# A change to a kernel

A Trainium2 kernel in Tile for eight cores. Each change is traced through the code before it is run; then its result is given, and at the end why.

## The reference

~~~python
import numpy as np
import jax
import jax.numpy as jnp
def _softmax(x, axis=-1):
    return jax.nn.softmax(x, axis=axis)
def _gelu(x):
    return jax.nn.gelu(x, approximate=True)
def _silu(x):
    return jax.nn.silu(x)
def _sigmoid(x):
    return jax.nn.sigmoid(x)
def _layernorm(x, axis=-1, eps=1e-05):
    m = jnp.mean(x, axis=axis, keepdims=True)
    v = jnp.var(x, axis=axis, keepdims=True)
    return (x - m) / jnp.sqrt(v + eps)
def _scatter_add(tgt, idx, src, axis=0):
    return tgt.at[idx].add(src)
def _segment_sum(src, seg, n):
    return jax.ops.segment_sum(src, seg, n)
kernel_name = 'mk_rec_standalone_d1_rec_r8_f1486a'
def setup_float32(seed: int=0):
    np.random.seed(seed)
    _w = jnp.asarray
    def _rec_inputs():
        import jax
        import jax.numpy as jnp
        _rk = jax.random.key(0)
        r_feature = -0.0002422 + 0.999987 * jax.random.normal(jax.random.fold_in(_rk, 1), (2048, 200, 64), jnp.float32)
        return r_feature
    r_feature = _rec_inputs()
    def _L0_rec_setup():
        import jax, jax.numpy as jnp
        import numpy as np
        B, F, E = (256, 200, 64)
        key = jax.random.key(0)
        k1, k2 = jax.random.split(key)
        feature = jax.random.normal(k1, (B, F, E), dtype=jnp.float32)
        weight = 0.01 * jax.random.normal(k2, (F, E, E), dtype=jnp.float32)
        return {'feature': feature, 'weight': weight}
    _L0_rec_all = _L0_rec_setup()
    _L0_rec_in = {k: v for k, v in _L0_rec_all.items() if k in ('weight',)}
    del _L0_rec_all
    return {'r_feature': r_feature, 'L0_rec_weight': _L0_rec_in['weight']}
def reference_float32(r_feature, L0_rec_weight):
    import jax
    import jax.numpy as jnp
    def _L0_rec_ref(feature, weight):
        import jax, jax.numpy as jnp
        import numpy as np
        B, F, E = (256, 200, 64)
        bilinear = jnp.einsum('bie,ied->bid', feature, weight)
        out = jnp.einsum('bid,bjd->bij', bilinear, feature)
        return out
    y = _L0_rec_ref(r_feature, L0_rec_weight)
    return y
_drawn_inputs = setup_float32
def setup_float32(seed=0):
    import zlib
    import numpy as np
    out = dict(_drawn_inputs(seed))
    spreads = {}
    factors = {}
    for name, (base, spread) in spreads.items():
        noise = np.random.default_rng([zlib.crc32(name.encode()), seed]).standard_normal(out[name].shape)
        drawn = base * np.exp(spread * noise) if base else spread * noise
        out[name] = jnp.asarray(drawn.astype(out[name].dtype))
    for name, factor in factors.items():
        out[name] = (out[name] * factor).astype(out[name].dtype)
    return out
def setup_inputs():
    return {k: jnp.asarray(v).astype(jnp.bfloat16) for k, v in setup_float32(0).items()}
def reference(**inputs):
    out = reference_float32(**{k: v.astype(jnp.float32) for k, v in inputs.items()})
    return jax.tree.map(lambda v: v.astype(jnp.bfloat16), out)
~~~

## The kernel

This version passes the check below.

~~~python
import concourse.bass as bass
from concourse import mybir
from concourse.libnrt import (
    PhysicalAddress,
    get_dma_mask_from_physical,
    logical_to_physical_core_id,
)
BF16 = mybir.dt.bfloat16
F32 = mybir.dt.float32
B, F, E = 2048, 200, 64
NM = F // 2
NS = 7
PB = 4
OWN = 32
NR = (B - OWN) // (NS * PB)
PIECES = [4] + [8] * 8 + [4]
NPART = 4
PM = NM // NPART
D = 4
NENG = 8
NF = 3
NT = 2
NO = 4
GR = [7, 6, 6, 6]
CREDIT_INC = 2
assert sum(PIECES) == NR
def input_shard_spec():
    return {}
def low_bits(mask, n):
    out = 0
    for b in range(16):
        if mask >> b & 1 and n:
            out |= 1 << b
            n -= 1
    assert n == 0
    return out
def row_chunks(c, parts):
    out = []
    for part in range(parts):
        lo, hi = part * NM // parts, (part + 1) * NM // parts
        n = -(-(hi - lo) // (512 // c))
        out += [(lo + (hi - lo) * x // n, lo + (hi - lo) * (x + 1) // n, part) for x in range(n)]
    return out
def kernel(tc, ins, outs):
    nc = tc.nc
    f, w, out = ins["r_feature"], ins["L0_rec_weight"], outs[0]
    sp, pe, act, dve, gps = nc.sync, nc.tensor, nc.scalar, nc.vector, nc.gpsimd
    engs = [(act, act.copy), (dve, dve.tensor_copy)]
    with tc.sbuf_pool(name="sb", bufs=1) as pool, tc.psum_pool(name="ps", bufs=1) as pp:
        recv = [pool.tile([NM, NS, PB * 2 * F], BF16, name=f"recv{i}") for i in range(D)]
        ident = pool.tile([128, 128], BF16, name="ident")
        w2 = pool.tile([128, NM, 128], BF16, name="w2")
        fb = [pool.tile([128, 25, 128], BF16, name=f"fb{i}") for i in range(NF)]
        tb = [pool.tile([128, 32, NM], BF16, name=f"tb{i}") for i in range(NT)]
        gb = [pool.tile([128, 2, 32, NM], BF16, name=f"gb{i}") for i in range(NT)]
        ob = [pool.tile([NM, PB * 2 * F], BF16, name=f"ob{i}") for i in range(NO)]
        tp = [pp.tile([128, 8, 128], BF16, name=f"tp{i}") for i in range(2)]
        gp = [pp.tile([128, 512], F32, name=f"gp{i}") for i in range(2)]
        op = [pp.tile([128, 2, 512], F32, name=f"op{i}") for i in range(2)]
        credit = [tc.alloc_semaphore(f"credit{i}") for i in range(D)]
        sent = [tc.alloc_semaphore(f"sent{i}") for i in range(NO)]
        fld = [tc.alloc_semaphore(f"fld{i}") for i in range(NF)]
        wld = [tc.alloc_semaphore(f"wld{i}") for i in range(NPART)]
        wdup = tc.alloc_semaphore("wdup")
        inig = tc.alloc_semaphore("inig")
        pT = tc.alloc_semaphore("pT")
        eT = [tc.alloc_semaphore("eTa"), tc.alloc_semaphore("eTv")]
        pG = [tc.alloc_semaphore("pG0"), tc.alloc_semaphore("pG1")]
        eG = [tc.alloc_semaphore("eGa"), tc.alloc_semaphore("eGv")]
        pO = tc.alloc_semaphore("pO")
        eO = [tc.alloc_semaphore("eOa"), tc.alloc_semaphore("eOv")]
        pid = nc.partition_id()
        def w_load(part, h):
            ms = slice(part * PM, (part + 1) * PM)
            src = w[:, :, :].rearrange("(m h) e d -> h e m d", h=2)
            return act.dma_start(out=w2[64 * h : 64 * h + 64, ms, 0:64], in_=src[h, :, ms, :])
        def w_dup(part):
            ms = slice(part * PM, (part + 1) * PM)
            return dve.tensor_copy(out=w2[:, ms, 64:128], in_=w2[:, ms, 0:64])
        def mm_T(s, c, g):
            x0 = sum(GR[:g])
            for x in range(GR[g]):
                last = pe.transpose(tp[g % 2][:, x, 0 : 4 * c], fb[s % NF][0 : 4 * c, x0 + x, :], ident[0 : 4 * c, 0 : 4 * c])
            return last
        def ev_T(s, c, g):
            x0 = sum(GR[:g])
            dst = tb[s % NT][:, 0:c, :].rearrange("p b (g x) -> p (b g) x", g=4)[:, :, x0 : x0 + GR[g]]
            return engs[g % 2][1](out=dst, in_=tp[g % 2][:, 0 : GR[g], 0 : 4 * c].rearrange("p x c -> p c x"))
        def mm_G(s, c, m0, m1, h):
            for m in range(m0, m1):
                last = pe.matmul(
                    gp[h][:, (m - m0) * c : (m - m0 + 1) * c],
                    lhsT=w2[64 * h : 64 * h + 64, m, :],
                    rhs=tb[s % NT][64 * h : 64 * h + 64, 0:c, m],
                    start=True, stop=True,
                )
            return last
        def ev_G(s, c, m0, m1, h):
            src = gp[h][:, 0 : (m1 - m0) * c].rearrange("p (m b) -> p b m", b=c)
            return engs[h][1](out=gb[s % NT][:, h, 0:c, m0:m1], in_=src)
        def mm_O(s, z, m0, m1):
            for x in range(2):
                b = 2 * z + x
                for h in range(2):
                    for j in range(2):
                        last = pe.matmul(
                            op[z % 2][0 : m1 - m0, j, x * F + h * NM : x * F + (h + 1) * NM],
                            lhsT=gb[s % NT][64 * j : 64 * j + 64, h, b, m0:m1],
                            rhs=tb[s % NT][64 * j : 64 * j + 64, b, :],
                            start=True, stop=True,
                        )
            return last
        def ev_O(v, z, n):
            zz = z % 2
            dst = ob[v % NO][0:n, 2 * F * 2 * zz : 2 * F * 2 * (zz + 1)].rearrange("p (q j) -> p j q", j=2)
            return engs[zz][1](out=dst, in_=op[zz][0:n, :, 0 : 2 * F])
        steps = []
        u0 = 0
        for s, n in enumerate(PIECES):
            steps.append((s, PB * n, u0, NPART if s == 0 else 1))
            u0 += n
        sends = []
        for s, c, u0, parts in steps:
            for part in range(parts):
                for x in range(c // PB):
                    sends.append((u0 + x, part * NM // parts, (part + 1) * NM // parts))
        def senders(arr0, arr):
            fr = f[OWN:B, :, :].rearrange("(u q b) (g r) e -> u q b g (r e)", q=NS, b=PB, g=4)
            q = nc.s_assert_within(pid - 1, 0, NS - 1, skip_runtime_bounds_check_because="only cores 1 to 7 run this branch")
            def load(s, c, u0):
                if s >= NF:
                    sp.wait_ge(pT, 4 * (s - NF + 1))
                sp.dma_start(
                    out=fb[s % NF][0 : 4 * c, :, :],
                    in_=fr[u0 : u0 + c // PB, bass.ds(q, 1), :, :, :],
                ).then_inc(fld[s % NF], 16)
            load(*steps[0][:3])
            for part in range(NPART):
                for h in range(2):
                    w_load(part, h).then_inc(wld[part], 16)
            for one in steps[1:]:
                load(*one[:3])
            gps.memset(ident[:], 0.0).then_inc(inig, 1)
            gps.wait_ge(inig, 1)
            gps.affine_select(
                out=ident[:], in_=ident[:], compare_op=mybir.AluOpType.not_equal, fill=1.0,
                base=0, pattern=[[-1, 128]], channel_multiplier=1,
            ).then_inc(inig, 1)
            chunks = {s: row_chunks(c, parts) for s, c, _, parts in steps}
            g_done = {}
            o_done = {}
            n_g = n_o = 0
            for s, c, _, parts in steps:
                for x in range(len(chunks[s])):
                    n_g += 1
                    g_done[s, x] = n_g
                for part in range(parts):
                    for z in range(c // 2):
                        n_o += 1
                        o_done[s, part, z] = n_o
            def last_o(s):
                _, c, _, parts = steps[s]
                return o_done[s, parts - 1, c // 2 - 1]
            def pe_T(s, c):
                pe.wait_ge(fld[s % NF], 16 * (s // NF + 1))
                for g in range(4):
                    n = 4 * s + g
                    if n >= 2:
                        pe.wait_ge(eT[g % 2], (n - 2) // 2 + 1)
                    mm_T(s, c, g).then_inc(pT, 1)
            def pe_G(s, c, x):
                m0, m1, part = chunks[s][x]
                n = g_done[s, x]
                if x == 0:
                    for e in eT:
                        pe.wait_ge(e, 2 * s + 2)
                if s == 0:
                    pe.wait_ge(wdup, part + 1)
                for h in range(2):
                    if n >= 2:
                        pe.wait_ge(eG[h], n - 1)
                    mm_G(s, c, m0, m1, h).then_inc(pG[h], 1)
            def pe_O(s, part, parts, z):
                n = o_done[s, part, z]
                if n >= 3:
                    pe.wait_ge(eO[z % 2], (n - 3) // 2 + 1)
                mm_O(s, z, part * NM // parts, (part + 1) * NM // parts).then_inc(pO, 1)
            def last_chunk(s, part):
                return max(x for x, one in enumerate(chunks[s]) if one[2] == part)
            def step_pe(s, c, parts):
                for part in range(parts):
                    for x, one in enumerate(chunks[s]):
                        if one[2] == part:
                            pe_G(s, c, x)
                    for h in range(2):
                        pe.wait_ge(eG[h], g_done[s, last_chunk(s, part)])
                    for z in range(c // 2):
                        pe_O(s, part, parts, z)
            pe.wait_ge(inig, 2)
            pe_T(0, steps[0][1])
            for s, c, _, parts in steps:
                step_pe(s, c, parts)
                if s + 1 < len(steps):
                    pe_T(s + 1, steps[s + 1][1])
            def do_T(s, c):
                for g in range(4):
                    eng = engs[g % 2][0]
                    eng.wait_ge(pT, 4 * s + g + 1)
                    if g < 2 and s >= NT:
                        eng.wait_ge(pO, last_o(s - NT))
                    ev_T(s, c, g).then_inc(eT[g % 2], 1)
            def step_ev(s, c, parts):
                v = sum(1 for one in sends if one[0] < steps[s][2]) + (
                    0 if s == 0 else 0
                )
                for part in range(parts):
                    if s == 0:
                        dve.wait_ge(wld[part], 32)
                        w_dup(part).then_inc(wdup, 1)
                    for x, (m0, m1, p) in enumerate(chunks[s]):
                        if p != part:
                            continue
                        for h in range(2):
                            engs[h][0].wait_ge(pG[h], g_done[s, x])
                            if s >= NT and x == 0:
                                engs[h][0].wait_ge(pO, last_o(s - NT))
                            ev_G(s, c, m0, m1, h).then_inc(eG[h], 1)
                    m0, m1 = part * NM // parts, (part + 1) * NM // parts
                    for z in range(c // 2):
                        eng = engs[z % 2][0]
                        eng.wait_ge(pO, o_done[s, part, z])
                        if v >= NO:
                            eng.wait_ge(sent[v % NO], NENG * (v // NO))
                        ev_O(v, z, m1 - m0).then_inc(eO[z % 2], 1)
                        if z % 2:
                            v += 1
            do_T(0, steps[0][1])
            for s, c, _, parts in steps:
                step_ev(s, c, parts)
                if s + 1 < len(steps):
                    do_T(s + 1, steps[s + 1][1])
            for arm in gps.switch_core_id(n=128):
                rank = arm.logical % 8
                if rank == 0:
                    continue
                home = logical_to_physical_core_id(arm.logical - rank, arm.node_id_4)
                to = PhysicalAddress.from_phys(home, node_id=arm.node_id_4)
                mask = low_bits(get_dma_mask_from_physical(int(arm) % 128, home), NENG)
                for v, (u, m0, m1) in enumerate(sends):
                    for e in eO:
                        gps.wait_ge(e, v + 1)
                    if u >= D:
                        gps.wait_ge(credit[u % D], CREDIT_INC * (u // D))
                    sem = arr[u % D] if m1 == NM else arr0[m0 // PM][u]
                    gps.remote_dma(
                        recv[u % D][m0:m1, rank - 1, :],
                        ob[v % NO][0 : m1 - m0, :],
                        remote_sem=sem, local_sem=sent[v % NO],
                        pid=to.pnc, routing_id=to.rid, dma_engine_mask=mask,
                    )
                for x in range(NO):
                    gps.wait_ge(sent[x], NENG * len(range(x, len(sends), NO)))
        def gather(cc, s0, s1):
            rows = out[:, :, :].rearrange("b (m h) j -> m b (h j)", h=2)
            c = OWN // 2
            for s in range(2):
                sp.dma_start(
                    out=fb[s][0 : 4 * c, :, :],
                    in_=f[s * c : (s + 1) * c, :, :].rearrange("b (g r) e -> (b g) (r e)", g=4),
                )
            for part in range(NPART):
                for h in range(2):
                    w_load(part, h)
            gps.memset(ident[:], 0.0)
            gps.affine_select(
                out=ident[:], in_=ident[:], compare_op=mybir.AluOpType.not_equal, fill=1.0,
                base=0, pattern=[[-1, 128]], channel_multiplier=1,
            )
            def own(s, part, parts):
                m0, m1 = part * NM // parts, (part + 1) * NM // parts
                if part == 0:
                    for g in range(4):
                        mm_T(s, c, g)
                        ev_T(s, c, g)
                if s == 0:
                    w_dup(part)
                for a, b, p in row_chunks(c, parts):
                    if p == part:
                        for h in range(2):
                            mm_G(s, c, a, b, h)
                            ev_G(s, c, a, b, h)
                for x in range(c // PB):
                    v = x
                    for z in (2 * x, 2 * x + 1):
                        mm_O(s, z, m0, m1)
                        ev_O(v, z, m1 - m0)
                    b0 = s * c + x * PB
                    sp.dma_start(
                        out=rows[m0:m1, b0 : b0 + PB, :],
                        in_=ob[v % NO][0 : m1 - m0, :].rearrange("p (b q) -> p b q", b=PB),
                    )
            def theirs(u, sem, inc, m0, m1):
                slot = recv[u % D]
                cc.wait_inc(sem, inc, acquire=[slot[m0:m1, :, :]])
                b0 = OWN + u * NS * PB
                cut = m0 + (m1 - m0) // 16 * 16 if m1 - m0 > 32 else m1
                for lo, hi in ((m0, cut), (cut, m1)):
                    if lo < hi:
                        sp.dma_start(
                            out=rows[lo:hi, b0 : b0 + NS * PB, :],
                            in_=slot[lo:hi, :, :].rearrange("p s (b q) -> p (s b) q", b=PB),
                        )
            n0 = PIECES[0]
            for part in range(NPART):
                own(0, part, NPART)
                for u in range(n0):
                    sem = s1[u % D] if part == NPART - 1 else s0[part][u]
                    theirs(u, sem, NS * NENG, part * PM, (part + 1) * PM)
            own(1, 0, 1)
            for u in range(NR):
                if u >= n0:
                    theirs(u, s1[u % D], NS * NENG, 0, NM)
                if u + D < NR:
                    x = gps.remote_sem_update_broadcast(credit[u % D], release=[recv[u % D][:]])
                    assert x.ins.remote_sem_inc() == 8 * CREDIT_INC
            with tc.tile_critical(name="credits"):
                for i in range(D):
                    gps.wait_ge(credit[i], CREDIT_INC * len(range(i, NR - D, D)))
        n0 = PIECES[0]
        with tc.collective(
            replica_groups=[list(range(8))], shared_outs=[r[:] for r in recv], sems=D + (NPART - 1) * n0
        ) as cc:
            s1 = cc.sems[0:D]
            s0 = [[cc.sems[D + p * n0 + u] for u in range(n0)] for p in range(NPART - 1)]
            cc.wait_entry_barrier(synchronizes=[])
            with tc.If(pid == 0) as cond:
                with tc.manual_schedule(engines={mybir.EngineType.SP, mybir.EngineType.Pool}):
                    gather(cc, s0, s1)
            with cond.Else():
                with tc.tile_critical(name="senders"):
                    senders([[x.sem for x in y] for y in s0], [x.sem for x in s1])
~~~

## The check

Each version is built for the chip and then run in the instruction-level simulator with its race detector on. The run must end, and the outputs must be finite and agree with the reference within bounds. A version can fail by a data race, a semaphore race, a deadlock, NaN or inf, wrong values, a read of memory that it has not written, or a refusal by the build. The simulator fills memory that was never written with NaN and refuses most reads of bytes that still belong to an earlier tile. Tile gives a tile its slot at its first write; tiles of one tag take their slots in the order in which the code first writes them, while other ready work may be reordered; a deadlock over slots is found when the kernel is built.

## Change 1, to the kernel above

~~~diff
--- before.py
+++ after.py
@@ -11,19 +11,22 @@
 NM = F // 2
 NS = 7
 PB = 4
-OWN = 32
-NR = (B - OWN) // (NS * PB)
-PIECES = [4] + [8] * 8 + [4]
+C0 = 8
+NQ, QB = 4, 2
+C1 = 24
+B0 = 8 * C0
+BASE = 8 * (C0 + C1)
+R0, R1 = C0 // PB, (C0 + C1) // PB
+NR = R1 + (B - BASE) // (NS * PB)
+C = 32
 NPART = 4
 PM = NM // NPART
 D = 4
 NENG = 8
 NF = 3
 NT = 2
-NO = 4
-GR = [7, 6, 6, 6]
+NO = 6
 CREDIT_INC = 2
-assert sum(PIECES) == NR
 def input_shard_spec():
     return {}
 def low_bits(mask, n):
@@ -34,13 +37,12 @@
             n -= 1
     assert n == 0
     return out
-def row_chunks(c, parts):
-    out = []
-    for part in range(parts):
-        lo, hi = part * NM // parts, (part + 1) * NM // parts
-        n = -(-(hi - lo) // (512 // c))
-        out += [(lo + (hi - lo) * x // n, lo + (hi - lo) * (x + 1) // n, part) for x in range(n)]
-    return out
+def t_groups(c):
+    n = max(2, -(-25 // (1024 // (4 * c))))
+    return [(25 * x // n, 25 * (x + 1) // n) for x in range(n)]
+def row_chunks(c):
+    n = -(-NM // (512 // c))
+    return [(NM * x // n, NM * (x + 1) // n) for x in range(n)]
 def kernel(tc, ins, outs):
     nc = tc.nc
     f, w, out = ins["r_feature"], ins["L0_rec_weight"], outs[0]
@@ -49,196 +51,80 @@
     with tc.sbuf_pool(name="sb", bufs=1) as pool, tc.psum_pool(name="ps", bufs=1) as pp:
         recv = [pool.tile([NM, NS, PB * 2 * F], BF16, name=f"recv{i}") for i in range(D)]
         ident = pool.tile([128, 128], BF16, name="ident")
-        w2 = pool.tile([128, NM, 128], BF16, name="w2")
+        warm = pool.tile([1, 8], BF16, name="warm")
+        w2 = [pool.tile([128, PM, 128], BF16, name=f"w2_{i}") for i in range(NPART)]
         fb = [pool.tile([128, 25, 128], BF16, name=f"fb{i}") for i in range(NF)]
         tb = [pool.tile([128, 32, NM], BF16, name=f"tb{i}") for i in range(NT)]
         gb = [pool.tile([128, 2, 32, NM], BF16, name=f"gb{i}") for i in range(NT)]
+        gq = [pool.tile([128, 2, C0, 32], BF16, name=f"gq{i}") for i in range(2)]
         ob = [pool.tile([NM, PB * 2 * F], BF16, name=f"ob{i}") for i in range(NO)]
-        tp = [pp.tile([128, 8, 128], BF16, name=f"tp{i}") for i in range(2)]
+        oq = [pool.tile([128, QB * 2 * F], BF16, name=f"oq{i}") for i in range(NPART)]
+        tp = [pp.tile([128, 1024], BF16, name=f"tp{i}") for i in range(2)]
         gp = [pp.tile([128, 512], F32, name=f"gp{i}") for i in range(2)]
         op = [pp.tile([128, 2, 512], F32, name=f"op{i}") for i in range(2)]
-        credit = [tc.alloc_semaphore(f"credit{i}") for i in range(D)]
         sent = [tc.alloc_semaphore(f"sent{i}") for i in range(NO)]
-        fld = [tc.alloc_semaphore(f"fld{i}") for i in range(NF)]
-        wld = [tc.alloc_semaphore(f"wld{i}") for i in range(NPART)]
-        wdup = tc.alloc_semaphore("wdup")
-        inig = tc.alloc_semaphore("inig")
-        pT = tc.alloc_semaphore("pT")
-        eT = [tc.alloc_semaphore("eTa"), tc.alloc_semaphore("eTv")]
-        pG = [tc.alloc_semaphore("pG0"), tc.alloc_semaphore("pG1")]
-        eG = [tc.alloc_semaphore("eGa"), tc.alloc_semaphore("eGv")]
-        pO = tc.alloc_semaphore("pO")
-        eO = [tc.alloc_semaphore("eOa"), tc.alloc_semaphore("eOv")]
-        pid = nc.partition_id()
-        def w_load(part, h):
-            ms = slice(part * PM, (part + 1) * PM)
+        sentq = tc.alloc_semaphore("sentq")
+        def w_load(part, h, eng=sp):
             src = w[:, :, :].rearrange("(m h) e d -> h e m d", h=2)
-            return act.dma_start(out=w2[64 * h : 64 * h + 64, ms, 0:64], in_=src[h, :, ms, :])
+            return eng.dma_start(
+                out=w2[part][64 * h : 64 * h + 64, :, 0:64], in_=src[h, :, part * PM : (part + 1) * PM, :]
+            )
         def w_dup(part):
-            ms = slice(part * PM, (part + 1) * PM)
-            return dve.tensor_copy(out=w2[:, ms, 64:128], in_=w2[:, ms, 0:64])
-        def mm_T(s, c, g):
-            x0 = sum(GR[:g])
-            for x in range(GR[g]):
-                last = pe.transpose(tp[g % 2][:, x, 0 : 4 * c], fb[s % NF][0 : 4 * c, x0 + x, :], ident[0 : 4 * c, 0 : 4 * c])
+            return dve.tensor_copy(out=w2[part][:, :, 64:128], in_=w2[part][:, :, 0:64])
+        def mm_T(s, c, n, x0, x1):
+            for x in range(x0, x1):
+                last = pe.transpose(
+                    tp[n % 2][:, (x - x0) * 4 * c : (x - x0 + 1) * 4 * c], fb[s % NF][0 : 4 * c, x, :], ident[0 : 4 * c, 0 : 4 * c]
+                )
             return last
-        def ev_T(s, c, g):
-            x0 = sum(GR[:g])
-            dst = tb[s % NT][:, 0:c, :].rearrange("p b (g x) -> p (b g) x", g=4)[:, :, x0 : x0 + GR[g]]
-            return engs[g % 2][1](out=dst, in_=tp[g % 2][:, 0 : GR[g], 0 : 4 * c].rearrange("p x c -> p c x"))
+        def ev_T(s, c, n, x0, x1):
+            dst = tb[s % NT][:, 0:c, :].rearrange("p b (g x) -> p (b g) x", g=4)[:, :, x0:x1]
+            src = tp[n % 2][:, 0 : (x1 - x0) * 4 * c].rearrange("p (x c) -> p c x", c=4 * c)
+            return engs[n % 2][1](out=dst, in_=src)
         def mm_G(s, c, m0, m1, h):
             for m in range(m0, m1):
                 last = pe.matmul(
                     gp[h][:, (m - m0) * c : (m - m0 + 1) * c],
-                    lhsT=w2[64 * h : 64 * h + 64, m, :],
+                    lhsT=w2[m // PM][64 * h : 64 * h + 64, m % PM, :],
                     rhs=tb[s % NT][64 * h : 64 * h + 64, 0:c, m],
                     start=True, stop=True,
                 )
             return last
-        def ev_G(s, c, m0, m1, h):
+        def ev_G(c, m0, m1, h, dst):
             src = gp[h][:, 0 : (m1 - m0) * c].rearrange("p (m b) -> p b m", b=c)
-            return engs[h][1](out=gb[s % NT][:, h, 0:c, m0:m1], in_=src)
-        def mm_O(s, z, m0, m1):
+            return engs[h][1](out=dst, in_=src)
+        def mm_O(s, z):
             for x in range(2):
                 b = 2 * z + x
                 for h in range(2):
                     for j in range(2):
                         last = pe.matmul(
-                            op[z % 2][0 : m1 - m0, j, x * F + h * NM : x * F + (h + 1) * NM],
-                            lhsT=gb[s % NT][64 * j : 64 * j + 64, h, b, m0:m1],
+                            op[z % 2][0:NM, j, x * F + h * NM : x * F + (h + 1) * NM],
+                            lhsT=gb[s % NT][64 * j : 64 * j + 64, h, b, :],
                             rhs=tb[s % NT][64 * j : 64 * j + 64, b, :],
                             start=True, stop=True,
                         )
             return last
+        def mm_Q(part):
+            for x in range(QB):
+                for h in range(2):
+                    for j in range(2):
+                        for k in range(NQ):
+                            last = pe.matmul(
+                                op[part % 2][32 * k : 32 * k + 32, j, x * F + h * NM : x * F + (h + 1) * NM],
+                                lhsT=gq[part % 2][64 * j : 64 * j + 64, h, QB * k + x, :],
+                                rhs=tb[0][64 * j : 64 * j + 64, QB * k + x, :],
+                                start=True, stop=True,
+                            )
+            return last
+        def ev_Q(part, x):
+            dst = oq[part][:, 2 * F * x : 2 * F * (x + 1)].rearrange("p (q j) -> p j q", j=2)
+            return engs[x][1](out=dst, in_=op[part % 2][:, :, x * F : (x + 1) * F])
         def ev_O(v, z, n):
             zz = z % 2
-            dst = ob[v % NO][0:n, 2 * F * 2 * zz : 2 * F * 2 * (zz + 1)].rearrange("p (q j) -> p j q", j=2)
+            dst = ob[v % NO][0:n, 4 * F * zz : 4 * F * (zz + 1)].rearrange("p (q j) -> p j q", j=2)
             return engs[zz][1](out=dst, in_=op[zz][0:n, :, 0 : 2 * F])
-        steps = []
-        u0 = 0
-        for s, n in enumerate(PIECES):
-            steps.append((s, PB * n, u0, NPART if s == 0 else 1))
-            u0 += n
-        sends = []
-        for s, c, u0, parts in steps:
-            for part in range(parts):
-                for x in range(c // PB):
-                    sends.append((u0 + x, part * NM // parts, (part + 1) * NM // parts))
-        def senders(arr0, arr):
-            fr = f[OWN:B, :, :].rearrange("(u q b) (g r) e -> u q b g (r e)", q=NS, b=PB, g=4)
-            q = nc.s_assert_within(pid - 1, 0, NS - 1, skip_runtime_bounds_check_because="only cores 1 to 7 run this branch")
-            def load(s, c, u0):
-                if s >= NF:
-                    sp.wait_ge(pT, 4 * (s - NF + 1))
-                sp.dma_start(
-                    out=fb[s % NF][0 : 4 * c, :, :],
-                    in_=fr[u0 : u0 + c // PB, bass.ds(q, 1), :, :, :],
-                ).then_inc(fld[s % NF], 16)
-            load(*steps[0][:3])
-            for part in range(NPART):
-                for h in range(2):
-                    w_load(part, h).then_inc(wld[part], 16)
-            for one in steps[1:]:
-                load(*one[:3])
-            gps.memset(ident[:], 0.0).then_inc(inig, 1)
-            gps.wait_ge(inig, 1)
-            gps.affine_select(
-                out=ident[:], in_=ident[:], compare_op=mybir.AluOpType.not_equal, fill=1.0,
-                base=0, pattern=[[-1, 128]], channel_multiplier=1,
-            ).then_inc(inig, 1)
-            chunks = {s: row_chunks(c, parts) for s, c, _, parts in steps}
-            g_done = {}
-            o_done = {}
-            n_g = n_o = 0
-            for s, c, _, parts in steps:
-                for x in range(len(chunks[s])):
-                    n_g += 1
-                    g_done[s, x] = n_g
-                for part in range(parts):
-                    for z in range(c // 2):
-                        n_o += 1
-                        o_done[s, part, z] = n_o
-            def last_o(s):
-                _, c, _, parts = steps[s]
-                return o_done[s, parts - 1, c // 2 - 1]
-            def pe_T(s, c):
-                pe.wait_ge(fld[s % NF], 16 * (s // NF + 1))
-                for g in range(4):
-                    n = 4 * s + g
-                    if n >= 2:
-                        pe.wait_ge(eT[g % 2], (n - 2) // 2 + 1)
-                    mm_T(s, c, g).then_inc(pT, 1)
-            def pe_G(s, c, x):
-                m0, m1, part = chunks[s][x]
-                n = g_done[s, x]
-                if x == 0:
-                    for e in eT:
-                        pe.wait_ge(e, 2 * s + 2)
-                if s == 0:
-                    pe.wait_ge(wdup, part + 1)
-                for h in range(2):
-                    if n >= 2:
-                        pe.wait_ge(eG[h], n - 1)
-                    mm_G(s, c, m0, m1, h).then_inc(pG[h], 1)
-            def pe_O(s, part, parts, z):
-                n = o_done[s, part, z]
-                if n >= 3:
-                    pe.wait_ge(eO[z % 2], (n - 3) // 2 + 1)
-                mm_O(s, z, part * NM // parts, (part + 1) * NM // parts).then_inc(pO, 1)
-            def last_chunk(s, part):
-                return max(x for x, one in enumerate(chunks[s]) if one[2] == part)
-            def step_pe(s, c, parts):
-                for part in range(parts):
-                    for x, one in enumerate(chunks[s]):
-                        if one[2] == part:
-                            pe_G(s, c, x)
-                    for h in range(2):
-                        pe.wait_ge(eG[h], g_done[s, last_chunk(s, part)])
-                    for z in range(c // 2):
-                        pe_O(s, part, parts, z)
-            pe.wait_ge(inig, 2)
-            pe_T(0, steps[0][1])
-            for s, c, _, parts in steps:
-                step_pe(s, c, parts)
-                if s + 1 < len(steps):
-                    pe_T(s + 1, steps[s + 1][1])
-            def do_T(s, c):
-                for g in range(4):
-                    eng = engs[g % 2][0]
-                    eng.wait_ge(pT, 4 * s + g + 1)
-                    if g < 2 and s >= NT:
-                        eng.wait_ge(pO, last_o(s - NT))
-                    ev_T(s, c, g).then_inc(eT[g % 2], 1)
-            def step_ev(s, c, parts):
-                v = sum(1 for one in sends if one[0] < steps[s][2]) + (
-                    0 if s == 0 else 0
-                )
-                for part in range(parts):
-                    if s == 0:
-                        dve.wait_ge(wld[part], 32)
-                        w_dup(part).then_inc(wdup, 1)
-                    for x, (m0, m1, p) in enumerate(chunks[s]):
-                        if p != part:
-                            continue
-                        for h in range(2):
-                            engs[h][0].wait_ge(pG[h], g_done[s, x])
-                            if s >= NT and x == 0:
-                                engs[h][0].wait_ge(pO, last_o(s - NT))
-                            ev_G(s, c, m0, m1, h).then_inc(eG[h], 1)
-                    m0, m1 = part * NM // parts, (part + 1) * NM // parts
-                    for z in range(c // 2):
-                        eng = engs[z % 2][0]
-                        eng.wait_ge(pO, o_done[s, part, z])
-                        if v >= NO:
-                            eng.wait_ge(sent[v % NO], NENG * (v // NO))
-                        ev_O(v, z, m1 - m0).then_inc(eO[z % 2], 1)
-                        if z % 2:
-                            v += 1
-            do_T(0, steps[0][1])
-            for s, c, _, parts in steps:
-                step_ev(s, c, parts)
-                if s + 1 < len(steps):
-                    do_T(s + 1, steps[s + 1][1])
+        def arms():
             for arm in gps.switch_core_id(n=128):
                 rank = arm.logical % 8
                 if rank == 0:
@@ -246,96 +132,301 @@
                 home = logical_to_physical_core_id(arm.logical - rank, arm.node_id_4)
                 to = PhysicalAddress.from_phys(home, node_id=arm.node_id_4)
                 mask = low_bits(get_dma_mask_from_physical(int(arm) % 128, home), NENG)
-                for v, (u, m0, m1) in enumerate(sends):
-                    for e in eO:
-                        gps.wait_ge(e, v + 1)
-                    if u >= D:
-                        gps.wait_ge(credit[u % D], CREDIT_INC * (u // D))
-                    sem = arr[u % D] if m1 == NM else arr0[m0 // PM][u]
+                def send(to_ap, from_ap, sem, local):
                     gps.remote_dma(
-                        recv[u % D][m0:m1, rank - 1, :],
-                        ob[v % NO][0 : m1 - m0, :],
-                        remote_sem=sem, local_sem=sent[v % NO],
+                        to_ap, from_ap, remote_sem=sem, local_sem=local,
                         pid=to.pnc, routing_id=to.rid, dma_engine_mask=mask,
                     )
-                for x in range(NO):
-                    gps.wait_ge(sent[x], NENG * len(range(x, len(sends), NO)))
-        def gather(cc, s0, s1):
-            rows = out[:, :, :].rearrange("b (m h) j -> m b (h j)", h=2)
-            c = OWN // 2
-            for s in range(2):
+                gps.remote_dma_hostgen_rebase()
+                yield rank, send
+        def piece(rank, send, u, arr, credit):
+            v = u - R0
+            if u >= D:
+                gps.wait_ge(credit[u % D], CREDIT_INC * (u // D))
+            send(recv[u % D][:, rank - 1, :], ob[v % NO][0:NM, :], arr[u % D], sent[v % NO])
+        one_fld = [tc.alloc_semaphore(f"fa{i}") for i in range(2)]
+        wld = [tc.alloc_semaphore(f"wld{i}") for i in range(NPART)]
+        wdup = tc.alloc_semaphore("wdup")
+        inig = tc.alloc_semaphore("inig")
+        iniv = tc.alloc_semaphore("iniv")
+        pT1 = tc.alloc_semaphore("pT1")
+        eT1 = [tc.alloc_semaphore("eT1a"), tc.alloc_semaphore("eT1v")]
+        pG1 = [tc.alloc_semaphore("pG10"), tc.alloc_semaphore("pG11")]
+        eG1 = [tc.alloc_semaphore("eG1a"), tc.alloc_semaphore("eG1v")]
+        pO1 = tc.alloc_semaphore("pO1")
+        doq = [tc.alloc_semaphore(f"doq{i}") for i in range(NPART)]
+        dob = [tc.alloc_semaphore(f"dob{i}") for i in range(NO)]
+        none = tc.alloc_semaphore("none")
+        fin1 = tc.alloc_semaphore("fin1")
+        assert R1 - R0 == NO
+        def first_steps(arr0, arr, credit):
+            gps.sem_inc(none, 1)
+            w_load(0, 0, act).then_inc(wld[0], 16)
+            dve.memset(warm[:], 0.0).then_inc(iniv, 1)
+            act.wait_ge(iniv, 1)
+            act.copy(out=warm[:], in_=warm[:])
+            pid = nc.partition_id()
+            def load(s, lo, hi, c):
                 sp.dma_start(
                     out=fb[s][0 : 4 * c, :, :],
-                    in_=f[s * c : (s + 1) * c, :, :].rearrange("b (g r) e -> (b g) (r e)", g=4),
-                )
-            for part in range(NPART):
-                for h in range(2):
-                    w_load(part, h)
-            gps.memset(ident[:], 0.0)
+                    in_=f[lo:hi, :, :].rearrange("(u r b) (g x) e -> u r b g (x e)", r=8, b=PB, g=4)[
+                        :, bass.ds(pid, 1), :, :, :
+                    ],
+                ).then_inc(one_fld[s], 16)
+            load(0, 0, B0, C0)
+            w_load(0, 1).then_inc(wld[0], 16)
+            for part in range(1, NPART):
+                for h in range(2):
+                    w_load(part, h).then_inc(wld[part], 16)
+            sp.wait_ge(doq[0], 2)
+            load(1, B0, BASE, C1)
+            gps.memset(ident[:], 0.0).then_inc(inig, 1)
+            gps.wait_ge(inig, 1)
             gps.affine_select(
                 out=ident[:], in_=ident[:], compare_op=mybir.AluOpType.not_equal, fill=1.0,
                 base=0, pattern=[[-1, 128]], channel_multiplier=1,
-            )
-            def own(s, part, parts):
-                m0, m1 = part * NM // parts, (part + 1) * NM // parts
-                if part == 0:
-                    for g in range(4):
-                        mm_T(s, c, g)
-                        ev_T(s, c, g)
+            ).then_inc(inig, 1)
+            for one in gq:
+                dve.memset(one[:], 0.0).then_inc(iniv, 1)
+            t0, t1 = t_groups(C0), t_groups(C1)
+            n0, n1 = len(t0), len(t0) + len(t1)
+            pe.wait_ge(inig, 2)
+            n = 0
+            for s, c, groups in ((0, C0, t0), (1, C1, t1)):
+                pe.wait_ge(one_fld[s], 16)
+                for x0, x1 in groups:
+                    if n >= 2:
+                        pe.wait_ge(eT1[n % 2], n // 2)
+                    mm_T(s, c, n, x0, x1).then_inc(pT1, 1)
+                    n += 1
+                for x in range(2):
+                    pe.wait_ge(eT1[x], (n + 1 - x) // 2)
                 if s == 0:
-                    w_dup(part)
-                for a, b, p in row_chunks(c, parts):
-                    if p == part:
+                    for part in range(NPART):
+                        pe.wait_ge(wdup, part + 1)
                         for h in range(2):
-                            mm_G(s, c, a, b, h)
-                            ev_G(s, c, a, b, h)
-                for x in range(c // PB):
-                    v = x
-                    for z in (2 * x, 2 * x + 1):
-                        mm_O(s, z, m0, m1)
-                        ev_O(v, z, m1 - m0)
-                    b0 = s * c + x * PB
+                            if part:
+                                pe.wait_ge(eG1[h], part)
+                            mm_G(0, C0, part * PM, (part + 1) * PM, h).then_inc(pG1[h], 1)
+                        for h in range(2):
+                            pe.wait_ge(eG1[h], part + 1)
+                        if part >= 2:
+                            pe.wait_ge(doq[part - 2], 2)
+                        mm_Q(part).then_inc(pO1, 1)
+            g = NPART
+            for m0, m1 in row_chunks(C1):
+                for h in range(2):
+                    pe.wait_ge(eG1[h], g)
+                    mm_G(1, C1, m0, m1, h).then_inc(pG1[h], 1)
+                g += 1
+            for h in range(2):
+                pe.wait_ge(eG1[h], g)
+            for part in (NPART - 2, NPART - 1):
+                pe.wait_ge(doq[part], 2)
+            for z in range(C1 // 2):
+                if z >= 2 and z % 2 == 0:
+                    pe.wait_ge(dob[z // 2 - 1], 2)
+                mm_O(1, z).then_inc(pO1, 1)
+            pe.wait_ge(dob[NO - 1], 2)
+            pe.sem_inc(fin1, 1)
+            def do_T(s, c, groups, n):
+                for x0, x1 in groups:
+                    eng = engs[n % 2][0]
+                    eng.wait_ge(pT1, n + 1)
+                    ev_T(s, c, n, x0, x1).then_inc(eT1[n % 2], 1)
+                    n += 1
+            def dup(part):
+                if part < NPART:
+                    dve.wait_ge(wld[part], 32)
+                    w_dup(part).then_inc(wdup, 1)
+            do_T(0, C0, t0, 0)
+            act.wait_ge(iniv, 3)
+            dve.wait_ge(iniv, 3)
+            dup(0)
+            for part in range(NPART):
+                for h in range(2):
+                    engs[h][0].wait_ge(pG1[h], part + 1)
+                    ev_G(C0, part * PM, (part + 1) * PM, h, gq[part % 2][:, h, :, 0:PM]).then_inc(eG1[h], 1)
+                dup(part + 1)
+                for x in range(2):
+                    engs[x][0].wait_ge(pO1, part + 1)
+                    ev_Q(part, x).then_inc(doq[part], 1)
+            do_T(1, C1, t1, n0)
+            g = NPART
+            for m0, m1 in row_chunks(C1):
+                g += 1
+                for h in range(2):
+                    engs[h][0].wait_ge(pG1[h], g)
+                    ev_G(C1, m0, m1, h, gb[1][:, h, 0:C1, m0:m1]).then_inc(eG1[h], 1)
+            for z in range(C1 // 2):
+                eng = engs[z % 2][0]
+                eng.wait_ge(pO1, NPART + z + 1)
+                ev_O(z // 2, z, NM).then_inc(dob[z // 2], 1)
+            for rank, send in arms():
+                for part in range(NPART):
+                    gps.wait_ge(doq[part], 2)
+                    for k in range(NQ):
+                        u, half = k // R0, k % R0
+                        send(
+                            recv[u][part * PM : (part + 1) * PM, rank - 1, 2 * F * QB * half : 2 * F * QB * (half + 1)],
+                            oq[part][32 * k : 32 * k + PM, :],
+                            arr0[part][u] if part < NPART - 1 else arr[u], sentq,
+                        )
+                for u in range(R0, R1):
+                    gps.wait_ge(dob[u - R0], 2)
+                    piece(rank, send, u, arr, credit)
+                gps.wait_ge(sentq, NPART * NQ * NENG)
+                for x in range(NO):
+                    gps.wait_ge(sent[x], NENG)
+            return pid
+        first_done = {(none, 1): recv}
+        for i in range(NPART):
+            first_done[doq[i], 2] = [oq[i]]
+        for i in range(NO):
+            first_done[dob[i], 2] = [ob[i]]
+        first_done[fin1, 1] = [ident, warm, *w2, *fb[0:2], *tb, gb[1], *gq, *tp, *gp, *op]
+        fld = [tc.alloc_semaphore(f"fld{i}") for i in range(NF)]
+        pT = tc.alloc_semaphore("pT")
+        eT = [tc.alloc_semaphore("eTa"), tc.alloc_semaphore("eTv")]
+        pG = [tc.alloc_semaphore("pG0"), tc.alloc_semaphore("pG1")]
+        eG = [tc.alloc_semaphore("eGa"), tc.alloc_semaphore("eGv")]
+        pO = tc.alloc_semaphore("pO")
+        eO = [tc.alloc_semaphore("eOa"), tc.alloc_semaphore("eOv")]
+        fin = tc.alloc_semaphore("fin")
+        last_step = 2 + (NR - R1) * PB // C
+        steps = range(2, last_step)
+        nt, ng, no = len(t_groups(C)), len(row_chunks(C)), C // 2
+        def senders(pid, arr, credit):
+            fr = f[BASE:B, :, :].rearrange("(u q b) (g r) e -> u q b g (r e)", q=NS, b=PB, g=4)
+            q = nc.s_assert_within(pid - 1, 0, NS - 1, skip_runtime_bounds_check_because="only cores 1 to 7 run this branch")
+            sp.wait_ge(sentq, NPART * NQ * NENG)
+            for s in steps:
+                i = s - 2
+                if i >= NF:
+                    sp.wait_ge(pT, nt * (i - NF + 1))
+                sp.dma_start(
+                    out=fb[s % NF][:, :, :],
+                    in_=fr[i * C // PB : (i + 1) * C // PB, bass.ds(q, 1), :, :, :],
+                ).then_inc(fld[s % NF], 16)
+            def wait_T(eng, n):
+                for x in range(2):
+                    if (n + 1 - x) // 2:
+                        eng.wait_ge(eT[x], (n + 1 - x) // 2)
+            for s in steps:
+                i = s - 2
+                pe.wait_ge(fld[s % NF], 16 * (i // NF + 1))
+                for y, (x0, x1) in enumerate(t_groups(C)):
+                    n = nt * i + y
+                    if n >= 2:
+                        pe.wait_ge(eT[n % 2], n // 2)
+                    mm_T(s, C, n, x0, x1).then_inc(pT, 1)
+                wait_T(pe, nt * (i + 1))
+                for x, (m0, m1) in enumerate(row_chunks(C)):
+                    for h in range(2):
+                        if ng * i + x:
+                            pe.wait_ge(eG[h], ng * i + x)
+                        mm_G(s, C, m0, m1, h).then_inc(pG[h], 1)
+                for h in range(2):
+                    pe.wait_ge(eG[h], ng * (i + 1))
+                for z in range(no):
+                    n = no * i + z
+                    if n >= 2:
+                        pe.wait_ge(eO[z % 2], n // 2)
+                    mm_O(s, z).then_inc(pO, 1)
+            for s in steps:
+                i = s - 2
+                for y, (x0, x1) in enumerate(t_groups(C)):
+                    n = nt * i + y
+                    eng = engs[n % 2][0]
+                    eng.wait_ge(pT, n + 1)
+                    if y < 2 and i >= NT:
+                        eng.wait_ge(pO, no * (i - NT + 1))
+                    ev_T(s, C, n, x0, x1).then_inc(eT[n % 2], 1)
+                for x, (m0, m1) in enumerate(row_chunks(C)):
+                    for h in range(2):
+                        eng = engs[h][0]
+                        eng.wait_ge(pG[h], ng * i + x + 1)
+                        if x == 0 and i >= NT:
+                            eng.wait_ge(pO, no * (i - NT + 1))
+                        ev_G(C, m0, m1, h, gb[s % NT][:, h, :, m0:m1]).then_inc(eG[h], 1)
+                for z in range(no):
+                    v = R1 - R0 + (no * i + z) // 2
+                    eng = engs[z % 2][0]
+                    eng.wait_ge(pO, no * i + z + 1)
+                    eng.wait_ge(sent[v % NO], NENG * (v // NO))
+                    ev_O(v, z, NM).then_inc(eO[z % 2], 1)
+            for rank, send in arms():
+                for u in range(R1, NR):
+                    for e in eO:
+                        gps.wait_ge(e, u - R1 + 1)
+                    piece(rank, send, u, arr, credit)
+                for x in range(NO):
+                    gps.wait_ge(sent[x], NENG * len(range(x, NR - R0, NO)))
+            gps.sem_inc(fin, 1)
+        later_done = {(fin, 1): [ident, *recv, *w2, *fb, *tb, *gb, *ob, *tp, *gp, *op]}
+        def gather(cc, s0, s1, cred):
+            rows = out[:, :, :].rearrange("b (m h) j -> m b (h j)", h=2)
+            inc = NS * NENG
+            def own_part(part):
+                for k in range(NQ):
+                    b0 = k // R0 * 8 * PB + k % R0 * QB
                     sp.dma_start(
-                        out=rows[m0:m1, b0 : b0 + PB, :],
-                        in_=ob[v % NO][0 : m1 - m0, :].rearrange("p (b q) -> p b q", b=PB),
+                        out=rows[part * PM : (part + 1) * PM, b0 : b0 + QB, :],
+                        in_=oq[part][32 * k : 32 * k + PM, :].rearrange("p (b q) -> p b q", b=QB),
                     )
-            def theirs(u, sem, inc, m0, m1):
+            def first_round(part, u):
+                ms = slice(part * PM, (part + 1) * PM)
+                sem = s0[part][u] if part < NPART - 1 else s1[u]
+                cc.wait_inc(sem, (NQ // R0) * inc, acquire=[recv[u][ms, :, :]])
+                b0 = u * 8 * PB + PB
+                sp.dma_start(
+                    out=rows[ms, b0 : b0 + NS * PB, :],
+                    in_=recv[u][ms, :, :].rearrange("p q (b x) -> p (q b) x", b=PB),
+                )
+            def own_piece(u):
+                b0 = u * 8 * PB
+                sp.dma_start(
+                    out=rows[:, b0 : b0 + PB, :],
+                    in_=ob[u - R0][0:NM, :].rearrange("p (b q) -> p b q", b=PB),
+                )
+            def later_round(u):
                 slot = recv[u % D]
-                cc.wait_inc(sem, inc, acquire=[slot[m0:m1, :, :]])
-                b0 = OWN + u * NS * PB
-                cut = m0 + (m1 - m0) // 16 * 16 if m1 - m0 > 32 else m1
-                for lo, hi in ((m0, cut), (cut, m1)):
-                    if lo < hi:
-                        sp.dma_start(
-                            out=rows[lo:hi, b0 : b0 + NS * PB, :],
-                            in_=slot[lo:hi, :, :].rearrange("p s (b q) -> p (s b) q", b=PB),
-                        )
-            n0 = PIECES[0]
+                cc.wait_inc(s1[u % D], inc, acquire=[slot[:, :, :]])
+                b0 = u * 8 * PB + PB if u < R1 else BASE + (u - R1) * NS * PB
+                for lo, hi in ((0, 96), (96, NM)):
+                    sp.dma_start(
+                        out=rows[lo:hi, b0 : b0 + NS * PB, :],
+                        in_=slot[lo:hi, :, :].rearrange("p s (b q) -> p (s b) q", b=PB),
+                    )
+            def give(u):
+                if u + D < NR:
+                    x = gps.remote_sem_update_broadcast(cred[u % D].sem, release=[recv[u % D][:]])
+                    assert x.ins.remote_sem_inc() == 8 * CREDIT_INC
             for part in range(NPART):
-                own(0, part, NPART)
-                for u in range(n0):
-                    sem = s1[u % D] if part == NPART - 1 else s0[part][u]
-                    theirs(u, sem, NS * NENG, part * PM, (part + 1) * PM)
-            own(1, 0, 1)
-            for u in range(NR):
-                if u >= n0:
-                    theirs(u, s1[u % D], NS * NENG, 0, NM)
-                if u + D < NR:
-                    x = gps.remote_sem_update_broadcast(credit[u % D], release=[recv[u % D][:]])
-                    assert x.ins.remote_sem_inc() == 8 * CREDIT_INC
-            with tc.tile_critical(name="credits"):
-                for i in range(D):
-                    gps.wait_ge(credit[i], CREDIT_INC * len(range(i, NR - D, D)))
-        n0 = PIECES[0]
+                own_part(part)
+                for u in range(R0):
+                    first_round(part, u)
+                    if part == NPART - 1:
+                        give(u)
+            for u in range(R0, NR):
+                if u < R1:
+                    own_piece(u)
+                later_round(u)
+                give(u)
+            for i in range(D):
+                cc.wait_inc(cred[i], CREDIT_INC * len(range(i, NR - D, D)), block_collective=True)
         with tc.collective(
-            replica_groups=[list(range(8))], shared_outs=[r[:] for r in recv], sems=D + (NPART - 1) * n0
+            replica_groups=[list(range(8))], shared_outs=[r[:] for r in recv], sems=2 * D + (NPART - 1) * R0
         ) as cc:
-            s1 = cc.sems[0:D]
-            s0 = [[cc.sems[D + p * n0 + u] for u in range(n0)] for p in range(NPART - 1)]
+            s1, cred = cc.sems[0:D], cc.sems[-D:]
+            s0 = [[cc.sems[D + p * R0 + u] for u in range(R0)] for p in range(NPART - 1)]
+            r0, r1, rc = [[x.sem for x in y] for y in s0], [x.sem for x in s1], [x.sem for x in cred]
             cc.wait_entry_barrier(synchronizes=[])
+            with tc.tile_critical(name="first", done=first_done):
+                pid = first_steps(r0, r1, rc)
             with tc.If(pid == 0) as cond:
                 with tc.manual_schedule(engines={mybir.EngineType.SP, mybir.EngineType.Pool}):
-                    gather(cc, s0, s1)
+                    gather(cc, s0, s1, cred)
             with cond.Else():
-                with tc.tile_critical(name="senders"):
-                    senders([[x.sem for x in y] for y in s0], [x.sem for x in s1])
+                with tc.tile_critical(name="later", done=later_done):
+                    senders(pid, r1, rc)
~~~

### Trace

1. The diff, in order.
 - Constants: B0=64, BASE=256, R0=2, R1=8, NR=8+1792/28=72, NO=6.
 - `t_groups` and `row_chunks` are reworked.
 - Tiles: `w2` becomes four tiles; `warm`, `gq`, `oq` are new; `tp` is flat; `ob` grows to six.
 - Helpers: `mm_Q` and `ev_Q` are new, and `mm_O` uses all 100 rows.
 - `arms` and `piece` hold the remote sends.
 - `first_steps` runs on all cores with its own semaphores and a `done` map.
 - `senders` is rewritten for steps 2 to 9.
 - `gather` now only moves results; credits become collective semaphores.

2. Space. SBUF bytes per partition: recv 89600, ident 256, w2 25600, fb 19200, tb 12800, gb 25600, gq 2048, ob 19200, oq 6400, which is 200704 plus the padded `warm`. That is more than 5 KiB under about 208 KiB. PSUM is two tp banks, two gp banks and four op banks, eight in all.

3. Shapes. `t_groups(8)` is (0,12),(12,25), at most 416 columns of 1024. `t_groups(24)` has three groups, at most 9*96=864. `t_groups(32)` has four, at most 7*128=896. `row_chunks(24)` gives five of 20 rows, 480 floats. `row_chunks(32)` gives seven of at most 15 rows, 480 floats. Each fits one bank.

4. Do the first transposes have their inputs and free banks? `pe.wait_ge(inig, 2)` covers ident, and `one_fld[s]` reaching 16 covers fb. Groups n=2,3,4 wait for `eT1[n % 2]` at 1,1,2, so the prior evacuation of that tp is complete. After step 1, n=5 gives waits of 3 and 2, matching three ACT and two DVE evacuations. Closed.

5. Is `gq` wholly written before PE reads 32 columns of it? `ev_G` writes 0:25; the DVE memsets write all 32 and bring `iniv` to 3 (one for `warm`, two here). ACT and DVE both wait for 3. Reuse at part 2 follows each engine's `ev_Q(0)`, which waited for `pO1` at 1, hence for `mm_Q(0)`. Closed. `w2[part]` is gated by `wld[part]` at 32 (two loads of 16) and then by `wdup` at part+1.

6. Does `mm_Q` break a TensorE rule? Row tile 64j writes bank j of op, so different row tiles never share a bank. Four k values write partitions 32k, different column tiles of one bank, which the Trainium skill's PSUM page permits. Each matmul stands alone with `start=True`, so cleared bits cost nothing. Reuse at part 2 waits for `doq[0]` at 2. Before `mm_O`, PE waits for `doq[2]` and `doq[3]`. Closed.

7. How is op read after `mm_Q`? The lines are `engs[x][0].wait_ge(pO1, part + 1)` and `ev_Q(part, x)`, with `in_=op[part % 2][:, :, x * F : (x + 1) * F]`. For part=0, x=0, ACT reads columns 0:200 of both banks of op[0] on all 128 partitions. For x=1, DVE reads columns 200:400 of the same two banks on the same partitions. Is one held until the other ends? ACT holds only `pO1>=1`; DVE holds the same value after `dup(1)`. Each then increments `doq[0]`, which neither engine awaits. No edge exists in either direction. Part 3 has no dup work, since `dup(4)` fails `part < NPART`, so both start on the one `mm_Q(3)` increment. The old reads gave each engine its own tile: `op[zz]`, `tp[g % 2]`, `gp[h]`. This one alone splits a bank by columns. The Trainium skill's PSUM page says that ScalarE and VectorE reads of one bank and quadrant collide, disjoint columns included. The code sits in `tile_critical`, where these hand-written waits are the only ones shown. This stays open as a bank conflict.

8. `mm_O` in the first phase: z=2 waits for `dob[0]` at 2, covering z=0 on ACT and z=1 on DVE, so both op tiles are free. The last wait, `dob[5]` at 2, precedes `fin1`. Each `dob` gets exactly two increments. Closed.

9. Sends of the first rounds: k gives u=k//2, half=k%2; part p receives 2*7*8=112 increments per u, equal to `(NQ // R0) * inc`. `sentq` totals 16*8=128, which is the awaited value. Columns 800*half with batches 2k+x agree with `rows` at u*32+4. Output order is right.

10. Credits: u=4 waits for `credit[0]` at 2, sent by core 0 after round 0 is stored. Core 0 takes no sending arm, so its first phase needs no remote event and no cycle forms. At u=71 the wait is 2*17=34; core 0's final count is 17 rounds per slot, also 34.

11. Later steps. i=0 uses fb[2], tb[0], gb[0]; i=3 waits for `pT` at 4 before refilling fb[2]; i=7 waits for 20, which is the end of i=4. `ev_O` at v=6 waits for `sent[0]` at 8, and v=69 waits for `sent[3]` at 88 after eleven earlier uses. The tb and gb overwrites at i=2 wait for `pO` at 16. PE op reuse at n=2 waits for `eO[0]` at 1. All close.

12. Weighing. Slots, counts, values and space close. The one surviving fault is step 7: ACT and DVE reading the same op banks with only a common predecessor, four times on every core. A detector that counted only pairs with a write would let it through, which is the remaining doubt. The forecast is a PSUM bank conflict between the two `ev_Q` reads, reported as a race.

Verdict before the run: it fails with a data race (chance of passing: 36 in 100).

### Result

The version failed with a data race.

~~~text
concourse.bass_interp.WorkerRaceCondition: Worker process crashed during simulation: 2 (exit code 1), 3 (exit code 1), 4 (exit code 1), 5 (exit code 1), 6 (exit code 1), 7 (exit code 1), 8 (exit code 1)
Worker 2 raised bass_rust.PsumBankConflict: PSUM bank conflict (core 1): DVE READ(op0_133) and the earlier Activation READ(op0_133) both use PSUM bank 4, partitions 0-31, and nothing orders them: the earlier instruction is Activation instruction #5 and engine DVE is only synchronized with Activation instructions through #4. Two engines may not access one 2048-byte PSUM bank within the same 32-partition quadrant at the same time, reads included and whether or not their bytes overlap (here partitions 0-127 on Activation and 0-127 on DVE): the bank is one single-ported RAM per partition and the h [cut]
Prior Instruction I-910 : ACT TensorCopy wait:S[pO1]>=1 out=[dt.bfloat16@oq0_125_set:[[800, 128], [1, 2], [2, 200]]] in=[dt.float32@op0_133_set:[[1024, 128], [512, 2], [1, 200]]]  update:S[doq0]++1 layer=timed_kernel
Current Instruction I-912 : DVE TensorCopy wait:S[pO1]>=1 out=[dt.bfloat16@oq0_125_set+400:[[800, 128], [1, 2], [2, 200]]] in=[dt.float32@op0_133_set+200:[[1024, 128], [512, 2], [1, 200]]]  update:S[doq0]++1 layer=timed_kernel
Prior Instruction Traceback:
File "kernel.py", line 426, in kernel
pid = first_steps(r0, r1, rc)
File "kernel.py", line 253, in first_steps
ev_Q(part, x).then_inc(doq[part], 1)
File "kernel.py", line 122, in ev_Q
return engs[x][1](
~~~

## Trying a fix

Step 7 found this fault. I-910 and I-912 are `ev_Q` for x=0 and x=1 on op0_133, bank 4, both after `pO1` at 1. Splitting partitions 0-63 from 64-127 separates the engines by quadrant, keeping the whole (q, j) interleave and both `doq` increments.

~~~diff
--- before.py
+++ after.py
@@ -119,6 +119,6 @@
             return last
         def ev_Q(part, x):
-            dst = oq[part][:, 2 * F * x : 2 * F * (x + 1)].rearrange("p (q j) -> p j q", j=2)
-            return engs[x][1](out=dst, in_=op[part % 2][:, :, x * F : (x + 1) * F])
+            dst = oq[part][64 * x : 64 * x + 64, :].rearrange("p (q j) -> p j q", j=2)
+            return engs[x][1](out=dst, in_=op[part % 2][64 * x : 64 * x + 64, :, 0 : 2 * F])
         def ev_O(v, z, n):
             zz = z % 2
~~~

ACT now reads quadrants 0 and 1, DVE quadrants 2 and 3, so no bank and quadrant is shared. All 800 columns and 128 rows of `oq` are still written, and each `doq` still gains 2. No space or count changes. The remaining risk is a second fault that this early stop hid, in the remote sends, the credits or the later steps; their counts closed in the trace, so passing is more likely than not. Chance of passing: 66 in 100.

The patched version passed the check.

The run confirms that the two `ev_Q` reads no longer conflict and that behind the early stop lay no second fault that the check reports; the patched version was not run on a chip. The patch cures the fault and adds no wait, so both engines may still read at once. It gives up full partition width: each instruction covers 64 partitions with 800 elements each, where it covered 128 with 400.

## Why change 1 failed

The deciding rule is on the Trainium skill's PSUM page and in the message: two engines may not access one PSUM bank within one 32-partition quadrant at the same time, reads and disjoint columns included. Before the change every evacuation had its tile to one engine, `tp[g % 2]`, `gp[h]` or `op[zz]`, so the same question never arose.

The fault is one that a chip can meet: the same page reports overlapping ScalarE and VectorE reads on one bank and quadrant as measured to raise `PSUM_COLLISION`, with colliding readers mostly getting wrong data.

The trace in hindsight. The forecast of a failure was right, and step 7 decided it. The doubt in step 12, that a detector might count "only pairs with a write", is settled: reads are included. The patched version changes only `ev_Q`, so the slots, counts and credits that steps 2 to 6 and 8 to 11 went through stay as they were, and the check passes with them.

To carry over. When one PSUM tile's evacuation is split between ScalarE and VectorE with hand-written waits, check that the two engines' parts share no bank within one quadrant, or that a wait orders the two instructions. A split by columns inside a bank is not enough, since two reads conflict when nothing but the same earlier semaphore value releases both.
